# A change to a kernel

A Trainium2 kernel in Tile for eight cores. Each change is traced through the code before it is run; then its result is given, and at the end why.

## The reference

~~~python
import numpy as np
import jax
import jax.numpy as jnp
def _softmax(x, axis=-1):
    return jax.nn.softmax(x, axis=axis)
def _gelu(x):
    return jax.nn.gelu(x, approximate=True)
def _silu(x):
    return jax.nn.silu(x)
def _sigmoid(x):
    return jax.nn.sigmoid(x)
def _layernorm(x, axis=-1, eps=1e-05):
    m = jnp.mean(x, axis=axis, keepdims=True)
    v = jnp.var(x, axis=axis, keepdims=True)
    return (x - m) / jnp.sqrt(v + eps)
def _scatter_add(tgt, idx, src, axis=0):
    return tgt.at[idx].add(src)
def _segment_sum(src, seg, n):
    return jax.ops.segment_sum(src, seg, n)
kernel_name = 'mk_macaron_d1_jaxref_r4_499d14'
def setup_float32(seed: int=0):
    np.random.seed(seed)
    _w = jnp.asarray
    def _L0_attn_setup():
        import jax, jax.numpy as jnp
        import numpy as np
        from jax import lax
        D_MODEL = 256
        D_STATE = 64
        D_CONV = 4
        EXPAND = 2
        D_INNER = D_MODEL * EXPAND
        BATCH = 2
        T = 256
        EPS = 1e-05
        key = jax.random.key(0)
        ks = jax.random.split(key, 8)
        s = 0.02
        return {'x': jax.random.normal(ks[0], (BATCH, T, D_MODEL), jnp.float32), 'norm_w': jnp.ones((D_MODEL,), jnp.float32), 'norm_b': jnp.zeros((D_MODEL,), jnp.float32), 'Win': jax.random.normal(ks[1], (D_MODEL, 2 * D_INNER), jnp.float32) * s, 'conv_w': jax.random.normal(ks[2], (D_INNER, 1, D_CONV), jnp.float32) * s, 'conv_b': jnp.zeros((D_INNER,), jnp.float32), 'dt_w': jax.random.normal(ks[3], (D_INNER, D_INNER), jnp.float32) * s, 'dt_b': jnp.zeros((D_INNER,), jnp.float32), 'A_log': jnp.broadcast_to(jnp.log(jnp.arange(1, D_STATE + 1, dtype=jnp.float32))[None, :], (D_INNER, D_STATE)).copy(), 'D': jnp.ones((D_INNER,), jnp.float32), 'Bp': jax.random.normal(ks[4], (D_INNER, D_STATE), jnp.float32) * s, 'Cp': jax.random.normal(ks[5], (D_INNER, D_STATE), jnp.float32) * s, 'Wout': jax.random.normal(ks[6], (D_INNER, D_MODEL), jnp.float32) * s}
    _L0_attn_in = _L0_attn_setup()
    def _L0_ffn_setup():
        import jax, jax.numpy as jnp
        import numpy as np
        INT4_QMAX = 7.0
        def simulate_quantize_int4(w):
            scale = jnp.max(jnp.abs(w)) / INT4_QMAX
            q = jnp.clip(jnp.round(w / scale), -8.0, 7.0)
            return q * scale
        key = jax.random.key(0)
        k_x, k_w, k_bias, k_a, k_b = jax.random.split(key, 5)
        d_in, features, rank = (256, 256, 16)
        x = jax.random.normal(k_x, (4, 2048, d_in), dtype=jnp.float32)
        kernel = jax.random.normal(k_w, (d_in, features), dtype=jnp.float32)
        bias = jax.random.normal(k_bias, (features,), dtype=jnp.float32)
        a = jax.random.normal(k_a, (d_in, rank), dtype=jnp.float32) * (1.0 / np.sqrt(d_in))
        b = jax.random.normal(k_b, (rank, features), dtype=jnp.float32) * 0.01
        return {'x': x, 'kernel': kernel, 'bias': bias, 'a': a, 'b': b}
    _L0_ffn_in = _L0_ffn_setup()
    _d = {'L0_attn_x': _L0_attn_in['x'], 'L0_attn_norm_w': _L0_attn_in['norm_w'], 'L0_attn_norm_b': _L0_attn_in['norm_b'], 'L0_attn_Win': _L0_attn_in['Win'], 'L0_attn_conv_w': _L0_attn_in['conv_w'], 'L0_attn_conv_b': _L0_attn_in['conv_b'], 'L0_attn_dt_w': _L0_attn_in['dt_w'], 'L0_attn_dt_b': _L0_attn_in['dt_b'], 'L0_attn_A_log': _L0_attn_in['A_log'], 'L0_attn_D': _L0_attn_in['D'], 'L0_attn_Bp': _L0_attn_in['Bp'], 'L0_attn_Cp': _L0_attn_in['Cp'], 'L0_attn_Wout': _L0_attn_in['Wout'], 'L0_ffn_kernel': _L0_ffn_in['kernel'], 'L0_ffn_bias': _L0_ffn_in['bias'], 'L0_ffn_a': _L0_ffn_in['a'], 'L0_ffn_b': _L0_ffn_in['b']}
    _x0 = _d['L0_attn_x']
    _d['L0_attn_x'] = jax.random.normal(jax.random.fold_in(jax.random.key(0), 1), (16, 512, 256), dtype=_x0.dtype)
    del _x0
    return _d
def reference_float32(L0_attn_x, L0_attn_norm_w, L0_attn_norm_b, L0_attn_Win, L0_attn_conv_w, L0_attn_conv_b, L0_attn_dt_w, L0_attn_dt_b, L0_attn_A_log, L0_attn_D, L0_attn_Bp, L0_attn_Cp, L0_attn_Wout, L0_ffn_kernel, L0_ffn_bias, L0_ffn_a, L0_ffn_b):
    def _L0_attn_ref(x, norm_w, norm_b, Win, conv_w, conv_b, dt_w, dt_b, A_log, D, Bp, Cp, Wout):
        import jax, jax.numpy as jnp
        import numpy as np
        from jax import lax
        D_MODEL = 256
        D_STATE = 64
        D_CONV = 4
        EXPAND = 2
        D_INNER = D_MODEL * EXPAND
        BATCH = 2
        T = 256
        EPS = 1e-05
        B_sz, T_len, _ = x.shape
        mu = jnp.mean(x, -1, keepdims=True)
        var = jnp.mean(jnp.square(x - mu), -1, keepdims=True)
        h = (x - mu) * lax.rsqrt(var + EPS) * norm_w + norm_b
        xz = h @ Win
        x_ssm, z = jnp.split(xz, 2, axis=-1)
        xc = jnp.pad(x_ssm, ((0, 0), (D_CONV - 1, 0), (0, 0))).transpose(0, 2, 1)
        xconv = lax.conv_general_dilated(xc, conv_w, (1,), 'VALID', dimension_numbers=('NCH', 'OIH', 'NCH'), feature_group_count=D_INNER)
        x_ssm = jax.nn.silu(xconv.transpose(0, 2, 1) + conv_b)
        dt = jax.nn.softplus(x_ssm @ dt_w + dt_b)
        A = -jnp.exp(A_log)
        Bt = x_ssm @ Bp
        Ct = x_ssm @ Cp
        def step(state, inp):
            x_t, dt_t, B_t, C_t = inp
            dA = jnp.exp(dt_t[:, :, None] * A[None])
            state = state * dA + (dt_t * x_t)[:, :, None] * B_t[:, None, :]
            y_t = jnp.einsum('bds,bs->bd', state, C_t)
            return (state, y_t)
        state0 = jnp.zeros((B_sz, D_INNER, D_STATE), x.dtype)
        xs = (x_ssm.transpose(1, 0, 2), dt.transpose(1, 0, 2), Bt.transpose(1, 0, 2), Ct.transpose(1, 0, 2))
        _, ys = lax.scan(step, state0, xs)
        y = ys.transpose(1, 0, 2)
        y = y + x_ssm * D[None, None, :]
        y = y * jax.nn.silu(z)
        return x + y @ Wout
    def _L0_ffn_ref(x, kernel, bias, a, b):
        import jax, jax.numpy as jnp
        import numpy as np
        INT4_QMAX = 7.0
        def simulate_quantize_int4(w):
            scale = jnp.max(jnp.abs(w)) / INT4_QMAX
            q = jnp.clip(jnp.round(w / scale), -8.0, 7.0)
            return q * scale
        w = simulate_quantize_int4(kernel)
        y = jnp.einsum('bsd,df->bsf', x, w) + bias
        lora = jnp.einsum('bsr,rf->bsf', jnp.einsum('bsd,dr->bsr', x, a), b)
        return y + lora
    x = L0_attn_x
    x = x + 0.5 * _L0_ffn_ref(_layernorm(x, axis=-1), L0_ffn_kernel, L0_ffn_bias, L0_ffn_a, L0_ffn_b)
    x = x + _L0_attn_ref(_layernorm(x, axis=-1), L0_attn_norm_w, L0_attn_norm_b, L0_attn_Win, L0_attn_conv_w, L0_attn_conv_b, L0_attn_dt_w, L0_attn_dt_b, L0_attn_A_log, L0_attn_D, L0_attn_Bp, L0_attn_Cp, L0_attn_Wout)
    x = x + 0.5 * _L0_ffn_ref(_layernorm(x, axis=-1), L0_ffn_kernel, L0_ffn_bias, L0_ffn_a, L0_ffn_b)
    return x
_drawn_inputs = setup_float32
def setup_float32(seed=0):
    import zlib
    import numpy as np
    out = dict(_drawn_inputs(seed))
    spreads = {'L0_attn_norm_w': (1.0, 0.6),
     'L0_attn_norm_b': (0.0, 0.8),
     'L0_attn_conv_b': (0.0, 0.8),
     'L0_attn_dt_b': (0.0, 0.8),
     'L0_attn_D': (1.0, 0.6)}
    factors = {'L0_attn_Win': 8.0,
     'L0_attn_conv_w': 8.0,
     'L0_attn_dt_w': 8.0,
     'L0_attn_A_log': 8.0,
     'L0_attn_Bp': 8.0,
     'L0_attn_Cp': 8.0,
     'L0_attn_Wout': 8.0,
     'L0_ffn_a': 8.0,
     'L0_ffn_b': 8.0}
    for name, (base, spread) in spreads.items():
        noise = np.random.default_rng([zlib.crc32(name.encode()), seed]).standard_normal(out[name].shape)
        drawn = base * np.exp(spread * noise) if base else spread * noise
        out[name] = jnp.asarray(drawn.astype(out[name].dtype))
    for name, factor in factors.items():
        out[name] = (out[name] * factor).astype(out[name].dtype)
    return out
def setup_inputs():
    return {k: jnp.asarray(v).astype(jnp.bfloat16) for k, v in setup_float32(0).items()}
def reference(**inputs):
    out = reference_float32(**{k: v.astype(jnp.float32) for k, v in inputs.items()})
    return jax.tree.map(lambda v: v.astype(jnp.bfloat16), out)
~~~

## The kernel

This version passes the check below.

~~~python
from contextlib import ExitStack
from concourse import bass, mybir
BF = mybir.dt.bfloat16
F32 = mybir.dt.float32
I32 = mybir.dt.int32
ALU = mybir.AluOpType
AF = mybir.ActivationFunctionType
ET = mybir.EngineType
AX = mybir.AxisListType
P = 128
NB = 2
T = 512
NT = NB * T
DM = 256
DI = 512
NS = 64
NJ = 8
TB = 32
NBLK = T // TB
NQ = TB // 8
SL = 512 // TB
PIECES = (171, 171, 170)
OFFS = (0, 171, 342, 512)
EPS = 1e-5
MAGIC = 12582912.0
HALF = (slice(0, 64), slice(64, 128))
def input_shard_spec():
    return {"L0_attn_x": (("core_a", "core_b", "hbm"), None, None)}
def kernel(tc, ins, outs):
    nc = tc.nc
    V, S, G, PE = nc.vector, nc.scalar, nc.gpsimd, nc.tensor
    x = ins["L0_attn_x"]
    w = {k[len("L0_attn_"):] if k.startswith("L0_attn_") else k[len("L0_"):]: v for k, v in ins.items()}
    out = outs[0]
    with ExitStack() as top:
        cp = top.enter_context(tc.sbuf_pool(name="const", bufs=1))
        ident = cp.tile([P, P], BF, name="ident")
        id64 = cp.tile([P, 64], BF, name="id64")
        perm = cp.tile([P, P], BF, name="perm")
        mask16 = cp.tile([P, SL], BF, name="mask16")
        negh = cp.tile([P, NJ], F32, name="negh")
        V.memset(negh[:], -0.5)
        ones = cp.tile([1, P], BF, name="ones")
        weff = cp.tile([P, 2, DM], BF, name="weff")
        hbias = cp.tile([1, DM], BF, name="hbias")
        wout = cp.tile([P, 4, DM], BF, name="wout")
        x1 = cp.tile([P, NJ, DM], F32, name="x1")
        winz = cp.tile([P, 2, DI], BF, name="winz")
        xnT = [cp.tile([P, 2, 4, P], BF, name=f"xnT{jh}") for jh in range(2)]
        hT = [t[:].rearrange("p k j c -> p k (j c)") for t in xnT]
        szT = cp.tile([P, 4, NT], BF, name="szT")
        xsDT = cp.tile([P, 4, NT], BF, name="xsDT")
        uts = [cp.tile([P, DI], BF, name=f"u{j}") for j in range(NJ)]
        bct = cp.tile([P, NJ, 2 * NS], BF, name="bct")
        cb = cp.tile([P, NJ], F32, name="cb")
        ct = cp.tile([P, T], BF, name="ct")
        dtS = cp.tile([P, 8, T], BF, name="dtS")
        aw = cp.tile([P, 8, NQ, NS], BF, name="aw")
        cw = [cp.tile([P, 32, 64], BF, name=f"cw{h}") for h in range(2)]
        def diag_from(dst, n, base, cm, step):
            G.affine_select(out=dst, in_=dst, compare_op=ALU.not_equal, fill=1.0, base=base,
                            pattern=[[step, n]], channel_multiplier=cm)
        ep = top.enter_context(tc.sbuf_pool(name="decay", bufs=2))
        dp = top.enter_context(tc.sbuf_pool(name="dd", bufs=2))
        bp = top.enter_context(tc.sbuf_pool(name="bwin", bufs=3))
        cbp = top.enter_context(tc.sbuf_pool(name="cbd", bufs=2))
        bwin, dds, es, ys, cbds = {}, {}, {}, {}, {}
        def prep_half(hb, eng):
            j, hh = divmod(hb, 2)
            bw = bp.tile([P, 32, 64], BF, name="bw")
            eng.tensor_tensor(bw[:], id64[:, hh * 32:hh * 32 + 32].unsqueeze(2).to_broadcast([P, 32, 64]),
                              bct[:, j, 0:NS].unsqueeze(1).to_broadcast([P, 32, 64]), ALU.mult)
            bwin[hb] = bw
        def prep_cw(hb, eng):
            hh = hb % 2
            flat = cw[hh][:].rearrange("p a b -> p (a b)")
            dst = bass.AP(flat.tensor, flat.offset + 32 * hh, [list(flat.ap[0]), [65, 32]])
            eng.tensor_copy(dst, ct[:, hb * 32:hb * 32 + 32])
        def prep_cb(j, eng):
            c = cbp.tile([P, 64], BF, name="cbd")
            eng.tensor_scalar(c[:], id64[:], cb[:, j:j + 1], None, ALU.mult)
            cbds[j] = c
        def prep_dd(k, eng, mask):
            dd = dp.tile([P, 8, SL, TB], BF, name="dd")
            for e in range(8):
                eng.tensor_tensor(dd[:, e], mask, dtS[:, e, k * TB:(k + 1) * TB].unsqueeze(1).to_broadcast([P, SL, TB]), ALU.mult)
            dds[k] = dd
        with ExitStack() as work:
            ap = work.enter_context(tc.psum_pool(name="a", bufs=2))
            def decay_unit(k, i):
                if i == 0:
                    es[k] = ep.tile([P, TB, DI], BF, name="E")
                e, q = divmod(i, NQ)
                a = ap.tile([P, SL, TB], F32, name="a")
                for s in range(2):
                    PE.matmul(a[HALF[s]], lhsT=aw[HALF[1 - s], e, q, :], rhs=dds[k][HALF[1 - s], e],
                              start=True, stop=True, skip_group_check=True)
                d0 = e * 64 + q * SL
                S.activation(es[k][:, :, d0:d0 + SL].rearrange("p t d -> p d t"), a[:], AF.Exp)
            with ExitStack() as pre:
                pp = pre.enter_context(tc.sbuf_pool(name="pre", bufs=1))
                psT = pre.enter_context(tc.psum_pool(name="psT", bufs=2))
                psM = pre.enter_context(tc.psum_pool(name="psM", bufs=4))
                xa = [pp.tile([P, 4, DM], BF, name=f"xa{jh}") for jh in range(2)]
                def load_x(jh):
                    for b in range(NB):
                        nc.sync.dma_start(out=xa[jh][HALF[b]],
                                          in_=x[b, jh * 256:(jh + 1) * 256].rearrange("(j t) m -> t j m", t=64))
                kw = pp.tile([P, 2, DM], BF, name="kw")
                S.dma_start(out=kw[:], in_=w["ffn_kernel"][:, :].rearrange("(k p) f -> p k f", p=P))
                load_x(0)
                la = pp.tile([P, 2, 16], BF, name="la")
                S.dma_start(out=la[:], in_=w["ffn_a"][:, :].rearrange("(k p) f -> p k f", p=P))
                lb = pp.tile([16, DM], BF, name="lb")
                S.dma_start(out=lb[:], in_=w["ffn_b"][:, :])
                bias_raw = pp.tile([1, DM], BF, name="bias_raw")
                S.dma_start(out=bias_raw[:], in_=w["ffn_bias"][:].unsqueeze(0))
                win = pp.tile([P, 2, DI], BF, name="win")
                winr = w["Win"][:, :].rearrange("(k p) f -> p k f", p=P)
                nc.sync.dma_start(out=win[:], in_=winr[:, :, 0:DI])
                load_x(1)
                al = pp.tile([P, 8, NS], BF, name="al")
                for h in range(2):
                    S.dma_start(out=al[HALF[h]], in_=w["A_log"][:, :].rearrange("(k p) f -> p k f", p=64))
                vr = pp.tile([16, P], BF, name="vr")
                for i, nm in enumerate(("conv_b", "dt_b", "D")):
                    nc.sync.dma_start(out=vr[4 * i:4 * i + 4, :], in_=w[nm][:].rearrange("(k p) -> k p", p=P))
                nc.sync.dma_start(out=vr[12:14, :], in_=w["norm_w"][:].rearrange("(k p) -> k p", p=P))
                nc.sync.dma_start(out=vr[14:16, :], in_=w["norm_b"][:].rearrange("(k p) -> k p", p=P))
                cvr = pp.tile([4, P * 4], BF, name="cvr")
                nc.sync.dma_start(out=cvr[:], in_=w["conv_w"][:, 0, :].rearrange("(k p) f -> k (p f)", p=P))
                dtw = pp.tile([P, 4, DI], BF, name="dtw")
                nc.sync.dma_start(out=dtw[:], in_=w["dt_w"][:, :].rearrange("(k p) f -> p k f", p=P))
                bcw = pp.tile([P, 4, 2 * NS], BF, name="bcw")
                nc.sync.dma_start(out=bcw[:, :, 0:NS], in_=w["Bp"][:, :].rearrange("(k p) f -> p k f", p=P))
                nc.sync.dma_start(out=bcw[:, :, NS:2 * NS], in_=w["Cp"][:, :].rearrange("(k p) f -> p k f", p=P))
                nc.sync.dma_start(out=winz[:], in_=winr[:, :, DI:2 * DI])
                nc.sync.dma_start(out=wout[:], in_=w["Wout"][:, :].rearrange("(k p) f -> p k f", p=P))
                vv = pp.tile([P, 32], F32, name="vv")
                am = pp.tile([P, 1], F32, name="am")
                amb = pp.tile([P, 1], BF, name="amb")
                g1 = pp.tile([1, 1], F32, name="g1")
                g1b = pp.tile([1, 1], BF, name="g1b")
                laT = pp.tile([16, 2, P], BF, name="laT")
                sc = pp.tile([P, 8], F32, name="sc")
                mx, s0, shi, slo, inv, nh, nl, rr = (sc[:, i:i + 1] for i in range(8))
                qc = pp.tile([P, 2 * DM], F32, name="qc")
                qd = pp.tile([P, 2 * DM], F32, name="qd")
                mq = pp.tile([P, NQ], F32, name="mq")
                mfull = pp.tile([P, SL, TB], BF, name="mfull")
                warm = pp.tile([P, 1], F32, name="warm")
                st = pp.tile([P, NJ, 6], F32, name="st")
                mv = pp.tile([P, NJ, 2], F32, name="mv")
                rs = pp.tile([P, NJ], F32, name="rs")
                xn = [pp.tile([P, 4, DM], BF, name=f"xn{jh}") for jh in range(2)]
                st2 = pp.tile([P, NJ, 6], F32, name="st2")
                mv2 = pp.tile([P, NJ, 2], F32, name="mv2")
                rs2 = pp.tile([P, NJ], F32, name="rs2")
                dg = pp.tile([P, 4, 4, P], BF, name="dg")
                xp = [pp.tile([P, 4, NB, 259], BF, name=f"xp{jh}") for jh in range(2)]
                xsT = xsDT
                dtT = [pp.tile([P, 4, 512], BF, name=f"dtT{jh}") for jh in range(2)]
                af = dtT[1][:].rearrange("p d t -> p (d t)")[:, 0:1024].bitcast(F32).rearrange("p (k s) -> p k s", k=8)
                bcp = qc[:].rearrange("p (j s) -> p j s", j=NJ)
                kwf = kw[:].rearrange("p k f -> p (k f)")
                def tok(jh):
                    return slice(jh * 512, (jh + 1) * 512)
                def split_b(ap):
                    return ap.rearrange("p (j b t) -> p j b t", b=NB, t=64)
                def ln1_stats(jh, jjs):
                    for jj in jjs:
                        j = jh * 4 + jj
                        V.bn_stats(st[:, j, :], xa[jh][:, jj, :])
                        V.bn_aggr(mv[:, j, :], st[:, j, :])
                def ln1_rs(jh):
                    r = slice(jh * 4, jh * 4 + 4)
                    V.tensor_scalar(rs[:, r], mv[:, r, 1], EPS, None, ALU.add)
                    G.tensor_tensor(rs[:, r], rs[:, r], negh[:, r], ALU.pow)
                def ln1_apply(jh):
                    pt = psT.tile([P, 1024], BF, name="pt")
                    for jj in range(4):
                        j = jh * 4 + jj
                        V.tensor_scalar(xn[jh][:, jj, :], xa[jh][:, jj, :], mv[:, j, 0:1], rs[:, j:j + 1], ALU.subtract, ALU.mult)
                        for k in range(2):
                            PE.transpose(pt[:, (k * 4 + jj) * P:(k * 4 + jj + 1) * P], xn[jh][:, jj, k * P:(k + 1) * P], ident[:])
                    S.activation(xnT[jh][:], pt[:].rearrange("p (k j c) -> p k j c", k=2, j=4), AF.Copy)
                def split(hi, lo, src):
                    V.tensor_single_scalar(hi.bitcast(I32), src.bitcast(I32), -4096, ALU.bitwise_and)
                    V.tensor_sub(lo, src, hi)
                def ffn1(jh, jp):
                    pm = psM.tile([P, 512], F32, name="pm")
                    for i in range(2):
                        jj = jp * 2 + i
                        o = pm[:, i * DM:(i + 1) * DM]
                        PE.matmul(o, lhsT=ident[:], rhs=xa[jh][:, jj, :], start=True, stop=False)
                        PE.matmul(o, lhsT=ones[:], rhs=hbias[:], start=False, stop=False)
                        for k in range(2):
                            PE.matmul(o, lhsT=xnT[jh][:, k, jj, :], rhs=weff[:, k, :], start=False, stop=(k == 1))
                    j = jh * 4 + jp * 2
                    S.activation(x1[:, j:j + 2, :], pm[:].rearrange("p (j f) -> p j f", j=2), AF.Copy)
                    return pm
                def ln2_stats(jh, jp, pm):
                    j0 = jh * 4 + jp * 2
                    for j in range(j0, j0 + 2):
                        V.bn_stats(st2[:, j, :], pm[:, (j - j0) * DM:(j - j0 + 1) * DM])
                    for j in range(j0, j0 + 2):
                        V.bn_aggr(mv2[:, j, :], st2[:, j, :])
                    r = slice(j0, j0 + 2)
                    V.tensor_scalar(rs2[:, r], mv2[:, r, 1], 1.0 + EPS, EPS * EPS, ALU.mult, ALU.add)
                    G.tensor_tensor(rs2[:, r], rs2[:, r], negh[:, r], ALU.pow)
                pts = {}
                def ln2_apply(jh):
                    pt = psT.tile([P, 1024], BF, name="pt")
                    for jj in range(4):
                        j = jh * 4 + jj
                        V.tensor_scalar(xn[jh][:, jj, :], x1[:, j, :], mv2[:, j, 0:1], rs2[:, j:j + 1], ALU.subtract, ALU.mult)
                        for k in range(2):
                            PE.transpose(pt[:, (k * 4 + jj) * P:(k * 4 + jj + 1) * P], xn[jh][:, jj, k * P:(k + 1) * P], ident[:])
                    pts[jh] = pt
                def ln2_close(jh):
                    pt = pts[jh]
                    S.activation(hT[jh][:, 0, :], pt[:, 0:512], AF.Identity, scale=vv[:, 12:13], bias=vv[:, 14:15])
                    V.tensor_scalar(hT[jh][:, 1, :], pt[:, 512:1024], vv[:, 13:14], vv[:, 15:16], ALU.mult, ALU.add)
                def inproj(jh):
                    for d in range(4):
                        pm = psM.tile([P, 512], F32, name="pm")
                        for k in range(2):
                            PE.matmul(pm[:], lhsT=win[:, k, d * P:(d + 1) * P], rhs=hT[jh][:, k, :], start=(k == 0), stop=(k == 1))
                        dst = xp[jh][:, d, :, 3:259].rearrange("p b (j t) -> p j b t", t=64)
                        if d % 2 == 0:
                            V.tensor_copy(dst, split_b(pm[:]))
                        else:
                            S.activation(dst, split_b(pm[:]), AF.Copy)
                    if jh == 0:
                        G.tensor_copy(xp[1][:, :, :, 0:3], xp[0][:, :, :, 256:259])
                def conv(jh, ds):
                    for d in ds:
                        pm = psM.tile([P, 512], F32, name="pm")
                        for k in range(4):
                            PE.matmul(pm[:], lhsT=dg[:, d, k, :],
                                      rhs=xp[jh][:, d, :, k:k + 256].rearrange("p b (j t) -> p j b t", t=64),
                                      start=(k == 0), stop=(k == 3))
                        S.activation(xsT[:, d, tok(jh)], pm[:], AF.Silu, bias=vv[:, d:d + 1])
                def dtproj(jh):
                    for d in range(4):
                        pm = psM.tile([P, 512], F32, name="pm")
                        for k in range(4):
                            PE.matmul(pm[:], lhsT=dtw[:, k, d * P:(d + 1) * P], rhs=xsT[:, k, tok(jh)], start=(k == 0), stop=(k == 3))
                        S.activation(dtT[jh][:, d, :], pm[:], AF.Softplus, bias=vv[:, 4 + d:5 + d])
                def dt_by_state(jh, eng):
                    for b in range(NB):
                        for g in range(2):
                            eng.tensor_copy(dtS[HALF[1 - b], g::2, jh * 256:(jh + 1) * 256].rearrange("p d (j t) -> p d j t", t=64),
                                            dtT[jh][HALF[g], :, :].rearrange("p d (j b t) -> p d j b t", b=NB, t=64)[:, :, :, b, :])
                def make_u(jh, eng):
                    eng.tensor_tensor(dtT[jh][:], dtT[jh][:], xsT[:, :, tok(jh)], ALU.mult)
                def u_by_token(jh, jj):
                    pt = psT.tile([P, 1024], BF, name="pt")
                    for d in range(4):
                        PE.transpose(pt[:, d * P:(d + 1) * P], dtT[jh][:, d, jj * P:(jj + 1) * P], ident[:])
                    V.tensor_copy(uts[jh * 4 + jj][:], pt[:, 0:DI])
                def make_bc(jh):
                    pm = psM.tile([P, 512], F32, name="pm")
                    for jj in range(4):
                        j = jh * 4 + jj
                        for k in range(4):
                            PE.matmul(pm[:, jj * P:(jj + 1) * P], lhsT=xsT[:, k, j * P:(j + 1) * P], rhs=bcw[:, k, :],
                                      start=(k == 0), stop=(k == 3))
                    V.tensor_copy(bct[:, jh * 4:jh * 4 + 4, :], pm[:].rearrange("p (j f) -> p j f", j=4))
                    pm = psM.tile([P, 512], F32, name="pm")
                    for b in range(NB):
                        for k in range(4):
                            PE.matmul(pm[HALF[b], 0:256], lhsT=bcw[:, k, NS:2 * NS], rhs=split_b(xsT[:, k, tok(jh)])[:, :, b, :],
                                      start=(k == 0), stop=(k == 3))
                    V.tensor_copy(ct[:, jh * 256:(jh + 1) * 256], pm[:, 0:256])
                def make_cb(jh):
                    js = slice(jh * 4, jh * 4 + 4)
                    V.tensor_mul(bcp[:, js], bct[:, js, 0:NS], bct[:, js, NS:2 * NS])
                    V.tensor_reduce(out=cb[:, js], in_=bcp[:, js], axis=AX.X, op=ALU.add)
                def filler(n):
                    pm = psM.tile([P, 512], F32, name="pm")
                    for _ in range(n):
                        PE.matmul(pm[:], lhsT=ident[:], rhs=win[:, 0, 0:512], start=True, stop=True)
                with tc.manual_schedule(engines={ET.PE, ET.DVE, ET.Activation, ET.Pool}):
                    V.memset(ones[:], 1.0)
                    V.memset(xp[0][:, :, :, 0:3], 0.0)
                    V.memset(warm[:], 0.0)
                    G.memset(ident[:], 0.0)
                    diag_from(ident[:], P, 0, 1, -1)
                    G.memset(id64[:], 0.0)
                    diag_from(id64[:], 64, 0, 1, -1)
                    diag_from(id64[:], 64, -64, 1, -1)
                    V.tensor_reduce(out=am[:], in_=kwf, axis=AX.X, op=ALU.max, apply_absolute_value=True)
                    V.tensor_copy(amb[:], am[:])
                    pt = psT.tile([P, 1024], BF, name="pt")
                    PE.transpose(pt[0:1, 0:P], amb[:], ident[:])
                    ln1_stats(0, (0, 1))
                    V.reduce_max(out=g1[:], in_=pt[0:1, 0:P], axis=AX.X)
                    V.tensor_copy(g1b[:], g1[:])
                    pm = psM.tile([P, 512], F32, name="pm")
                    PE.matmul(pm[:, 0:1], lhsT=ones[:], rhs=g1b[:], start=True, stop=True)
                    ln1_stats(0, (2, 3))
                    ln1_rs(0)
                    pt = psT.tile([P, 1024], BF, name="pt")
                    for k in range(2):
                        PE.transpose(pt[0:16, k * P:(k + 1) * P], la[:, k, :], ident[:])
                    S.activation(laT[:], pt[0:16, 0:2 * P].rearrange("p (k f) -> p k f", k=2), AF.Copy, scale=0.5)
                    pl = psM.tile([P, 512], F32, name="pm")
                    for k in range(2):
                        PE.matmul(pl[:, k * DM:(k + 1) * DM], lhsT=laT[:, k, :], rhs=lb[:], start=True, stop=True)
                    V.tensor_copy(mx, pm[:, 0:1])
                    V.tensor_scalar(s0, mx, 1.0 / 7.0, None, ALU.mult)
                    split(shi, slo, s0)
                    V.scalar_tensor_tensor(rr, shi, -7.0, mx, ALU.mult, ALU.add)
                    V.scalar_tensor_tensor(rr, slo, -7.0, rr, ALU.mult, ALU.add)
                    V.scalar_tensor_tensor(s0, rr, 1.0 / 7.0, s0, ALU.mult, ALU.add)
                    V.reciprocal(inv, s0)
                    V.tensor_scalar(qc[:], kwf, inv, -0.5, ALU.mult, ALU.add)
                    ln1_apply(0)
                    split(shi, slo, s0)
                    V.tensor_scalar(nh, shi, -1.0, None, ALU.mult)
                    V.tensor_scalar(nl, slo, -1.0, None, ALU.mult)
                    V.tensor_scalar(rr, s0, 0.5, None, ALU.mult)
                    V.tensor_scalar(qc[:], qc[:], MAGIC, MAGIC, ALU.add, ALU.subtract)
                    V.tensor_scalar(qc[:], qc[:], 0.5, None, ALU.add)
                    V.scalar_tensor_tensor(qd[:], qc[:], nh, kwf, ALU.mult, ALU.add)
                    V.scalar_tensor_tensor(qd[:], qc[:], nl, qd[:], ALU.mult, ALU.add)
                    V.scalar_tensor_tensor(qd[:], qd[:], inv, qc[:], ALU.mult, ALU.add)
                    V.tensor_scalar(qd[:], qd[:], MAGIC, MAGIC, ALU.add, ALU.subtract)
                    V.tensor_scalar(qd[:], qd[:], -8.0, 7.0, ALU.max, ALU.min)
                    V.scalar_tensor_tensor(weff[:].rearrange("p k f -> p (k f)"), qd[:], rr, pl[:], ALU.mult, ALU.add)
                    pt = psT.tile([P, 1024], BF, name="pt")
                    PE.transpose(pt[:, 0:16], vr[:], ident[0:16, 0:16])
                    for f in range(4):
                        PE.transpose(pt[:, 16 + 4 * f:20 + 4 * f], cvr[:].rearrange("k (p f) -> k p f", f=4)[:, :, f], ident[0:4, 0:4])
                    S.activation(hbias[:], bias_raw[:], AF.Copy, scale=0.5)
                    S.activation(vv[:], pt[:, 0:32], AF.Copy)
                    S.activation(af, al[:], AF.Exp)
                    S.activation(warm[:], warm[:], AF.Silu)
                    def taps(d):
                        for k in range(4):
                            S.activation(dg[:, d, k, :], ident[:], AF.Copy, scale=vv[:, 16 + 4 * k + d:17 + 4 * k + d])
                    taps(0)
                    taps(1)
                    G.memset(perm[:], 0.0)
                    diag_from(perm[:], P, -64, 1, -1)
                    diag_from(perm[:], P, 64, 1, -1)
                    filler(9)
                    pma = ffn1(0, 0)
                    pmb = ffn1(0, 1)
                    taps(2)
                    taps(3)
                    filler(4)
                    ln1_stats(1, (0, 1, 2, 3))
                    ln2_stats(0, 0, pma)
                    ln2_stats(0, 1, pmb)
                    ln1_rs(1)
                    ln2_apply(0)
                    ln1_apply(1)
                    ln2_close(0)
                    filler(3)
                    inproj(0)
                    pma = ffn1(1, 0)
                    pmb = ffn1(1, 1)
                    ln2_stats(1, 0, pma)
                    ln2_stats(1, 1, pmb)
                    conv(0, (0, 1, 2))
                    ln2_apply(1)
                    ln2_close(1)
                    conv(0, (3,))
                    inproj(1)
                    for h in range(2):
                        G.memset(cw[h][:], 0.0)
                    V.tensor_add(mask16[:], id64[:, 0:16], id64[:, 16:32])
                    for q in range(2, 4):
                        V.tensor_add(mask16[:], mask16[:], id64[:, q * 16:(q + 1) * 16])
                    G.tensor_copy(mfull[:], mask16[:].unsqueeze(2).to_broadcast([P, SL, TB]))
                    V.tensor_reduce(out=mq[:], in_=id64[:].rearrange("p (q r) -> p q r", r=SL), axis=AX.X, op=ALU.add)
                    for q in range(NQ):
                        V.tensor_scalar(aw[:, :, q, :], af, mq[:, q:q + 1], -1.0, ALU.mult, ALU.mult)
                    conv(1, range(4))
                    dtproj(0)
                    dt_by_state(0, V)
                    prep_dd(0, V, mfull[:])
                    make_bc(0)
                    prep_half(0, G)
                    dtproj(1)
                    make_u(0, V)
                    prep_cw(0, V)
                    make_cb(0)
                    prep_cb(0, V)
                    dt_by_state(1, V)
                    todo = iter(range(8 * NQ))
                    def units(n):
                        for _ in range(n):
                            decay_unit(0, next(todo))
                    units(2)
                    u_by_token(0, 0)
                    units(2)
                    u_by_token(0, 1)
                    make_u(1, V)
                    units(2)
                    u_by_token(0, 2)
                    units(2)
                    u_by_token(0, 3)
                    prep_dd(1, G, mask16[:].unsqueeze(2).to_broadcast([P, SL, TB]))
                    units(2)
                    for jj in range(4):
                        u_by_token(1, jj)
                        units(2)
                    make_bc(1)
                    make_cb(1)
                    prep_half(1, G)
                    units(2)
                    for d in range(4):
                        V.tensor_scalar(xsT[:, d, :], xsT[:, d, :], vv[:, 8 + d:9 + d], None, ALU.mult)
                    units(8 * NQ - 20)
            with ExitStack() as scan:
                gp = scan.enter_context(tc.sbuf_pool(name="g", bufs=4))
                hp = scan.enter_context(tc.psum_pool(name="h", bufs=4))
                yp = scan.enter_context(tc.psum_pool(name="y", bufs=2))
                def outer(t, p):
                    h = hp.tile([P, 512], F32, name="h")
                    n = PIECES[p]
                    for s in range(2):
                        PE.matmul(h[HALF[s], :n], lhsT=bwin[t // 32][HALF[s], t % 32, :],
                                  rhs=uts[t // 64][HALF[s], OFFS[p]:OFFS[p + 1]],
                                  start=True, stop=(t == 0), skip_group_check=True)
                    return h
                def ymm(t, g):
                    j = t // 64
                    if t % 64 == 0:
                        ys[j] = yp.tile([P, DI], F32, name="y")
                        for s in range(2):
                            PE.matmul(ys[j][HALF[1 - s], :], lhsT=cbds[j][HALF[s], :], rhs=uts[j][HALF[s], :],
                                      start=True, stop=False, skip_group_check=True)
                    if g is not None:
                        for s in range(2):
                            PE.matmul(ys[j][HALF[1 - s], :], lhsT=cw[(t // 32) % 2][HALF[s], t % 32, :], rhs=g[HALF[s], :],
                                      start=False, stop=(t % 64 == 63), skip_group_check=True)
                    if t % 64 == 63:
                        S.activation(uts[j][:], ys[j][:], AF.Copy)
                with tc.manual_schedule(engines={ET.PE, ET.DVE, ET.Activation, ET.Pool}):
                    hs = [outer(0, p) for p in range(3)]
                    nxt = outer(1, 0)
                    gprev = None
                    for t in range(1, T):
                        k, r = divmod(t, TB)
                        g = gp.tile([P, DI], BF, name="g")
                        for p in range(3):
                            n = PIECES[p]
                            V.tensor_tensor(g[:, OFFS[p]:OFFS[p + 1]], hs[p][:, :n], es[k][:, r, OFFS[p]:OFFS[p + 1]], ALU.mult)
                            if t < T - 1:
                                h = nxt
                                for s in range(2):
                                    PE.matmul(h[HALF[s], :n], lhsT=id64[HALF[s], :], rhs=g[HALF[s], OFFS[p]:OFFS[p + 1]],
                                              start=False, stop=True, skip_group_check=True)
                                hs[p] = h
                                tn, pn = (t, p + 1) if p < 2 else (t + 1, 0)
                                if tn < T - 1:
                                    nxt = outer(tn, pn)
                            if p == 0:
                                ymm(t - 1, gprev)
                            if p == 1 and k + 1 < NBLK:
                                if k > 0 or r < TB - 1:
                                    decay_unit(k + 1, r if k > 0 else r - 1)
                                else:
                                    decay_unit(1, r - 1)
                                    decay_unit(1, r)
                        if r == 2 and k + 1 < NBLK:
                            prep_cw(k + 1, G)
                        if r == 2:
                            if k + 2 < NBLK:
                                prep_dd(k + 2, G, mask16[:].unsqueeze(2).to_broadcast([P, SL, TB]))
                                prep_half(k + 2, G)
                                if k % 2 == 0:
                                    prep_cb((k + 2) // 2, G)
                        if t >= T - TB + 2 and t < T - TB + 18 and t % 2 == 0:
                            jh, d = divmod((t - (T - TB + 2)) // 2, 4)
                            a = ap.tile([P, 512], F32, name="a")
                            for kk in range(2):
                                PE.matmul(a[:], lhsT=winz[:, kk, d * P:(d + 1) * P], rhs=hT[jh][:, kk, :], start=(kk == 0), stop=(kk == 1))
                            S.activation(szT[:, d, jh * 512:(jh + 1) * 512], a[:], AF.Silu)
                        gprev = g
                    ymm(T - 1, gprev)
        with ExitStack() as post:
            qp = post.enter_context(tc.sbuf_pool(name="post", bufs=4))
            qs = post.enter_context(tc.sbuf_pool(name="posts", bufs=1))
            psA = post.enter_context(tc.psum_pool(name="psA", bufs=2))
            psB = post.enter_context(tc.psum_pool(name="psB", bufs=2))
            psC = post.enter_context(tc.psum_pool(name="psC", bufs=2))
            psD = post.enter_context(tc.psum_pool(name="psD", bufs=2))
            SEND = ((0, 1), (2, 3), (4, 5), (6,), (7,))
            mine = [qs.tile([P, len(js), DM], BF, name=f"mine{i}") for i, js in enumerate(SEND)]
            every = [qs.tile([P, 8, len(js) * DM], BF, name=f"every{i}") for i, js in enumerate(SEND)]
            yas, obs, x2s, x2ns, mvs = {}, {}, {}, {}, {}
            def s_gate(j):
                ya = psA.tile([P, 4, P], F32, name="ya")
                for d in range(4):
                    PE.matmul(ya[:, d, :], lhsT=uts[j][:, d * P:(d + 1) * P], rhs=perm[:], start=True, stop=False)
                    PE.matmul(ya[:, d, :], lhsT=ident[:], rhs=xsDT[:, d, j * P:(j + 1) * P], start=False, stop=True)
                yg = qp.tile([P, 4, P], BF, name="yg")
                V.tensor_tensor(yg[:], ya[:], szT[:, :, j * P:(j + 1) * P], ALU.mult)
                ob = psB.tile([P, DM], F32, name="ob")
                for d in range(4):
                    PE.matmul(ob[:], lhsT=yg[:, d, :], rhs=wout[:, d, :], start=(d == 0), stop=(d == 3))
                obs[j] = ob
            def s_norm(j):
                x2 = qp.tile([P, DM], F32, name="x2")
                V.tensor_add(x2[:], obs[j][:], x1[:, j, :])
                st3 = qp.tile([P, 6], F32, name="st3")
                mv3 = qp.tile([P, 2], F32, name="mv3")
                rs3 = qp.tile([P, 1], F32, name="rs3")
                V.bn_stats(st3[:], x2[:])
                V.bn_aggr(mv3[:], st3[:])
                V.tensor_scalar(rs3[:], mv3[:, 1:2], EPS, None, ALU.add)
                G.tensor_tensor(rs3[:], rs3[:], negh[:, 0:1], ALU.pow)
                x2s[j] = x2
                mvs[j] = (mv3, rs3)
            def s_ffn(j):
                mv3, rs3 = mvs[j]
                x2n = qp.tile([P, DM], BF, name="x2n")
                nm3 = qp.tile([P, 1], F32, name="nm3")
                V.scalar_tensor_tensor(nm3[:], mv3[:, 0:1], -1.0, rs3[:], ALU.mult, ALU.mult)
                S.activation(x2n[:], x2s[j][:], AF.Identity, bias=nm3[:], scale=rs3[:])
                pt = psC.tile([P, 2, P], BF, name="ptc")
                for k in range(2):
                    PE.transpose(pt[:, k, :], x2n[:, k * P:(k + 1) * P], ident[:])
                x2T = qp.tile([P, 2, P], BF, name="x2T")
                S.activation(x2T[:], pt[:], AF.Copy)
                pf = psD.tile([P, DM], F32, name="pf")
                PE.matmul(pf[:], lhsT=ones[:], rhs=hbias[:], start=True, stop=False)
                for k in range(2):
                    PE.matmul(pf[:], lhsT=x2T[:, k, :], rhs=weff[:, k, :], start=False, stop=(k == 1))
                yas[j] = pf
            def s_out(j):
                i = next(i for i, js in enumerate(SEND) if j in js)
                V.tensor_add(mine[i][:, j - SEND[i][0], :], yas[j][:], x2s[j][:])
                return i if j == SEND[i][-1] else None
            with tc.collective(replica_groups=[list(range(8))], shared_outs=[e[:] for e in every], sems=len(SEND)) as cc:
                sent = []
                def send(i):
                    cc.remote_dma_broadcast_einops(every[i][:], mine[i][:].rearrange("p j f -> p (j f)"), remote_sem=cc.sems[i],
                                                   repeat="R p f -> S p R f")
                def receive(i):
                    cc.wait_inc(cc.sems[i], 16, acquire=[every[i][:]])
                    for jj, j in enumerate(SEND[i]):
                        for b in range(NB):
                            eng = nc.sync if b == 0 else S
                            eng.dma_start(out=out[b::2, j * 64:(j + 1) * 64, :].rearrange("r t m -> t r m"),
                                          in_=every[i][HALF[b], :, jj * DM:(jj + 1) * DM])
                for step in range(NJ + 3):
                    if 3 <= step:
                        i = s_out(step - 3)
                        if i is not None:
                            send(i)
                    if 2 <= step < NJ + 2:
                        s_ffn(step - 2)
                    if 1 <= step < NJ + 1:
                        s_norm(step - 1)
                    if step < NJ:
                        s_gate(step)
                for i in range(len(SEND)):
                    receive(i)
~~~

## The check

Each version is built for the chip and then run in the instruction-level simulator with its race detector on. The run must end, and the outputs must be finite and agree with the reference within bounds. A version can fail by a data race, a semaphore race, a deadlock, NaN or inf, wrong values, a read of memory that it has not written, or a refusal by the build. The simulator fills memory that was never written with NaN and refuses most reads of bytes that still belong to an earlier tile. Tile gives a tile its slot at its first write; tiles of one tag take their slots in the order in which the code first writes them, while other ready work may be reordered; a deadlock over slots is found when the kernel is built.

## Change 1, to the kernel above

~~~diff
--- before.py
+++ after.py
@@ -87,11 +87,14 @@
             dds[k] = dd
         with ExitStack() as work:
             ap = work.enter_context(tc.psum_pool(name="a", bufs=2))
-            def decay_unit(k, i):
+            def decay_unit(k, i, pool=None):
                 if i == 0:
                     es[k] = ep.tile([P, TB, DI], BF, name="E")
                 e, q = divmod(i, NQ)
-                a = ap.tile([P, SL, TB], F32, name="a")
+                if pool is None:
+                    a = ap.tile([P, SL, TB], F32, name="a")
+                else:
+                    a = pool.tile([P, 512], F32, name="pm")[:].rearrange("p (d t) -> p d t", t=TB)
                 for s in range(2):
                     PE.matmul(a[HALF[s]], lhsT=aw[HALF[1 - s], e, q, :], rhs=dds[k][HALF[1 - s], e],
                               start=True, stop=True, skip_group_check=True)
@@ -393,8 +396,14 @@
                     todo = iter(range(8 * NQ))
                     def units(n):
                         for _ in range(n):
-                            decay_unit(0, next(todo))
-                    units(2)
+                            i = next(todo)
+                            decay_unit(0, i, psM if i % 3 else None)
+                    def zproj(jh, d):
+                        pt = psT.tile([P, 512], F32, name="pt")
+                        for k in range(2):
+                            PE.matmul(pt[:], lhsT=winz[:, k, d * P:(d + 1) * P], rhs=hT[jh][:, k, :], start=(k == 0), stop=(k == 1))
+                        V.tensor_copy(szT[:, d, tok(jh)], pt[:])
+                    units(4)
                     u_by_token(0, 0)
                     units(2)
                     u_by_token(0, 1)
@@ -404,17 +413,20 @@
                     units(2)
                     u_by_token(0, 3)
                     prep_dd(1, G, mask16[:].unsqueeze(2).to_broadcast([P, SL, TB]))
-                    units(2)
                     for jj in range(4):
+                        units(2)
                         u_by_token(1, jj)
-                        units(2)
                     make_bc(1)
                     make_cb(1)
                     prep_half(1, G)
-                    units(2)
+                    for jh in range(2):
+                        for d in range(4):
+                            zproj(jh, d)
+                            if d % 2:
+                                units(3)
                     for d in range(4):
                         V.tensor_scalar(xsT[:, d, :], xsT[:, d, :], vv[:, 8 + d:9 + d], None, ALU.mult)
-                    units(8 * NQ - 20)
+                    units(8 * NQ - 30)
             with ExitStack() as scan:
                 gp = scan.enter_context(tc.sbuf_pool(name="g", bufs=4))
                 hp = scan.enter_context(tc.psum_pool(name="h", bufs=4))
@@ -427,13 +439,13 @@
                                   rhs=uts[t // 64][HALF[s], OFFS[p]:OFFS[p + 1]],
                                   start=True, stop=(t == 0), skip_group_check=True)
                     return h
+                def open_y(j):
+                    ys[j] = yp.tile([P, DI], F32, name="y")
+                    for s in range(2):
+                        PE.matmul(ys[j][HALF[1 - s], :], lhsT=cbds[j][HALF[s], :], rhs=uts[j][HALF[s], :],
+                                  start=True, stop=False, skip_group_check=True)
                 def ymm(t, g):
                     j = t // 64
-                    if t % 64 == 0:
-                        ys[j] = yp.tile([P, DI], F32, name="y")
-                        for s in range(2):
-                            PE.matmul(ys[j][HALF[1 - s], :], lhsT=cbds[j][HALF[s], :], rhs=uts[j][HALF[s], :],
-                                      start=True, stop=False, skip_group_check=True)
                     if g is not None:
                         for s in range(2):
                             PE.matmul(ys[j][HALF[1 - s], :], lhsT=cw[(t // 32) % 2][HALF[s], t % 32, :], rhs=g[HALF[s], :],
@@ -441,6 +453,7 @@
                     if t % 64 == 63:
                         S.activation(uts[j][:], ys[j][:], AF.Copy)
                 with tc.manual_schedule(engines={ET.PE, ET.DVE, ET.Activation, ET.Pool}):
+                    open_y(0)
                     hs = [outer(0, p) for p in range(3)]
                     nxt = outer(1, 0)
                     gprev = None
@@ -461,6 +474,13 @@
                                     nxt = outer(tn, pn)
                             if p == 0:
                                 ymm(t - 1, gprev)
+                            if p == 2 and t % 64 == 52 and t < T - 64:
+                                open_y(t // 64 + 1)
+                            if p == 1 and k + 1 == NBLK:
+                                a = ap.tile([P, 512], F32, name="a")
+                                for s in range(2):
+                                    PE.matmul(a[HALF[s]], lhsT=aw[HALF[1 - s], 0, 0, :], rhs=szT[HALF[1 - s], 0, 0:512],
+                                              start=True, stop=True, skip_group_check=True)
                             if p == 1 and k + 1 < NBLK:
                                 if k > 0 or r < TB - 1:
                                     decay_unit(k + 1, r if k > 0 else r - 1)
@@ -477,10 +497,8 @@
                                     prep_cb((k + 2) // 2, G)
                         if t >= T - TB + 2 and t < T - TB + 18 and t % 2 == 0:
                             jh, d = divmod((t - (T - TB + 2)) // 2, 4)
-                            a = ap.tile([P, 512], F32, name="a")
-                            for kk in range(2):
-                                PE.matmul(a[:], lhsT=winz[:, kk, d * P:(d + 1) * P], rhs=hT[jh][:, kk, :], start=(kk == 0), stop=(kk == 1))
-                            S.activation(szT[:, d, jh * 512:(jh + 1) * 512], a[:], AF.Silu)
+                            c = szT[:, d, jh * 512:(jh + 1) * 512]
+                            S.activation(c, c, AF.Silu)
                         gprev = g
                     ymm(T - 1, gprev)
         with ExitStack() as post:
~~~

### Trace

1. Hunks in diff order.
 - `decay_unit` gains `pool`. With a pool it takes a `pm` tile of `psM` ([P, 512] F32, one bank) viewed as [P, 16, 32].
 - `units` draws `i` and sends `i % 3 != 0` to `psM`. New `zproj` writes `szT` from a `pt` tile of `psT` ([P, 512] F32). The first batch is `units(4)`.
 - `units(2)` moves before each `u_by_token(1, jj)`, eight `zproj` calls come with `units(3)` after odd `d`, and the tail is `units(8 * NQ - 30)`.
 - `open_y(j)` takes the opening of `ys[j]` out of `ymm`. `open_y(0)` runs first in the scan.
 - In the loop, `open_y(t // 64 + 1)` runs at `t % 64 == 52`, and unread matmuls into tag `a` run in the last block.
 - The late z projection becomes an in-place Silu on `szT`.

2. Unit count. NQ = 32 // 8 = 4, so there are 32 units. The batches are 4, 2, 2, 2 = 10, then 4 × 2 = 18, then two halves × two odd `d` × 3 = 30, then 32 − 30 = 2, making 32. The iterator is neither overrun nor left short, so every (e, q) column of `es[0]` is written. `i == 0` still allocates `E` and goes to `ap`, because 0 % 3 is 0.

3. Shape of the pooled `a`. 512 columns with t = 32 give d = 16 = SL. `a[HALF[s]]` is [64, 16, 32], the same shape as `dds[k][HALF[1 - s], e]`. Slicing a rearranged view is already how `hT[jh][:, 0, :]` works. The two halves cover all 128 partitions and 512 columns, so `S.activation(..., a[:], AF.Exp)` reads only bytes written through this tile.

4. Can the extra `pm` and `pt` tiles deadlock? PSUM in the pre phase is a 2 + psT 2 + psM 4 = 8 banks, unchanged. `zproj`'s F32 tile is 2048 bytes per partition, as is [P, 1024] BF, so slot size stays the same. The four engines keep written order. Each new `pm` is read by one ACT instruction written directly after its matmuls, and each new `pt` by one VectorE copy written directly after its matmuls. No earlier tile is held across them: `pma`, `pmb` and `pts[jh]` had their last readers long before, and `make_bc`'s two `pm` tiles are each copied out at once. Every slot wait therefore points to an instruction earlier in the text, and no cycle forms.

5. `zproj` inputs. `winz` is filled by a DMA in the pre phase. `hT[0]` and `hT[1]` are last written by `ln2_close(0)` and `ln2_close(1)`, both before `inproj(1)`; `xnT` is a const tile that nothing overwrites afterwards. The product uses the same `lhsT` and `rhs` as the removed matmuls, so the token order in `szT` is unchanged. The eight calls write d = 0..3 over `tok(0)` and `tok(1)`, all of [P, 4, 1024]. VectorE reads one PSUM operand and writes bf16 to SBUF, which is legal.

6. Is Silu applied to each piece exactly once? T − TB + 2 = 482 and even t below 498 give 482, 484, ..., 496, eight trips. (t − 482) // 2 runs 0..7 and divmod by 4 gives every (jh, d). Input and output are the same bf16 elements with unit step, elementwise on one ACT instruction. The extra rounding of z to bf16 before Silu is about 2^-9 relative, on a value that is rounded to bf16 after Silu anyway and then enters a bf16 product. The wrong-values suspicion rests only on this small rounding and does not carry.

7. Moved units and their sources. The first four decay units come after `prep_dd(0, ...)` and the `aw` loop. `u_by_token(1, jj)` still follows `make_u(1, V)`. `prep_dd(1, G, ...)` follows `dt_by_state(1, V)` and takes the second `dd` slot. The scaling of `xsT` by D still follows `make_bc(1)`, its last unscaled reader, and `make_u`. All read-before-overwrite relations keep their order in the text, and Tile adds the waits.

8. `open_y(0)`. It reads `cbds[0]` from `prep_cb(0, V)` and `uts[0]` from `u_by_token(0, 0)`, both in the pre phase. `ymm(0, None)` at t = 1 now does nothing; at t = 2, p = 0, `ymm(1, g)` adds to `ys[0]`, which is open.

9. Later openings. t % 64 == 52 with t < 448 gives 52, 116, ..., 436, opening j = 1..7. The first `ymm` of j = 1 is `ymm(64, g)` at loop t = 65, after t = 52. `ymm(448, g)` runs at t = 449, after 436. No j is missing or opened twice.

10. Sources and slots for those. `prep_cb((k + 2) // 2, G)` at r == 2, k even: t = 2 makes cb 1, t = 66 makes cb 2, t = 386 makes cb 7, each before its opening. `cbds[2]` reuses `cbds[0]`'s slot, whose only reader was `open_y(0)`. For `ys`, j = 2 at t = 116 needs the slot of `ys[0]`, released by the ACT copy issued in `ymm(63)` at t = 64. j = 7 at 436 needs `ys[5]`'s slot, whose copy is issued at t = 384. Two slots suffice.

11. Could the early opening clear `ys[j]`'s accumulation? The Trainium skill's PSUM page says a `first_mm` matmul clears written-bits over its own 2 KiB bank and the quadrants it writes. `ys[j + 1]` is [P, 512] F32, a full other bank, so `ys[j]` keeps its bits. Within the new bank the two starts go to disjoint 64-partition halves. Later `ymm` matmuls use the same row half for the same output half.

12. Does the early read of `uts[j + 1]` see y instead of u? `S.activation(uts[j][:], ys[j][:], AF.Copy)` for that j is issued only after `ymm(64j + 63)`, so at t = 64j − 12 the tile still holds u. That closes it.

13. The unread matmuls. k + 1 == NBLK means k = 15, t = 480..511, 32 pairs; `decay_unit` runs only for k + 1 < NBLK, so the branches exclude each other. `aw[HALF[1 - s], 0, 0, :]` is [64, 64] and `szT[HALF[1 - s], 0, 0:512]` is [64, 512], with equal start partitions, out [64, 512] F32. `szT[:, 0, 0:512]` was written by `zproj(0, 0)`. At t = 482 the Silu overwrites exactly this region after the p = 1 read; Tile records write-after-read, then read-after-write at t = 483. Either value is finite, and nothing reads `a`.

14. Slot reuse without a reader: consecutive `a` tiles in one slot are in order on the PE queue. The skill's PSUM page makes different row tiles of one tiling mode that write one bank × quadrant at the same time an error. Here s = 0 always pairs row half 1 with output half 0, and s = 1 the reverse, the same pairing as `decay_unit`. A quadrant therefore always sees the same row tile, and the last `decay_unit` tiles have ACT readers before release. In the post phase the next users of a bank are full 128-row matmuls, which need the same row groups; the tensor engine page says matmuls start and end in program order.

15. Weighing. The counts close (32 units, 8 Silu pieces, 7 later openings), the PSUM total stays at 8 banks, and all slot waits point backwards. The riskiest new access is the in-place Silu on `szT` between PE reads of the same bytes; it closes because `szT` is a Tile tile whose accesses are tracked, and `zproj` fills it completely beforehand. The forecast is that the version passes, with a small remainder for the reader-less `a` tiles.

Verdict before the run: it passes the check (chance of passing: 90 in 100).

### Result

The version passed the check.

## Why change 1 passed

A near version gave wrong values:

~~~text
AssertionError: relative error 8.820274e-01 > 2e-2
assert 0.8820273589697407 < 0.02
~~~

From that version to this one:

~~~diff
--- before.py
+++ after.py
@@ -440,10 +440,8 @@
                                   start=True, stop=(t == 0), skip_group_check=True)
                     return h
-                def open_y(j, c):
-                    if c == 0:
-                        ys[j] = yp.tile([P, DI], F32, name="y")
-                    n = slice(c * 128, (c + 1) * 128)
+                def open_y(j):
+                    ys[j] = yp.tile([P, DI], F32, name="y")
                     for s in range(2):
-                        PE.matmul(ys[j][HALF[1 - s], n], lhsT=cbds[j][HALF[s], :], rhs=uts[j][HALF[s], n],
+                        PE.matmul(ys[j][HALF[1 - s], :], lhsT=cbds[j][HALF[s], :], rhs=uts[j][HALF[s], :],
                                   start=True, stop=False, skip_group_check=True)
                 def ymm(t, g):
@@ -456,6 +454,5 @@
                         S.activation(uts[j][:], ys[j][:], AF.Copy)
                 with tc.manual_schedule(engines={ET.PE, ET.DVE, ET.Activation, ET.Pool}):
-                    for c in range(4):
-                        open_y(0, c)
+                    open_y(0)
                     hs = [outer(0, p) for p in range(3)]
                     nxt = outer(1, 0)
@@ -478,6 +475,6 @@
                             if p == 0:
                                 ymm(t - 1, gprev)
-                            if p == 2 and t % 64 >= 52 and t % 2 == 0 and t % 64 < 60 and t < T - 64:
-                                open_y(t // 64 + 1, (t % 64 - 52) // 2)
+                            if p == 2 and t % 64 == 52 and t < T - 64:
+                                open_y(t // 64 + 1)
                             if p == 1 and k + 1 == NBLK:
                                 a = ap.tile([P, 512], F32, name="a")
~~~

The easiest place to break is the opening of `ys[j]`. Its seed `cbds[j]` × `uts[j]` must survive until the `ymm` matmuls add to it with `start=False`.

The deciding rule is from the Trainium skill's PSUM page: a starting matmul clears the written-bits of its whole 2 KiB bank over the quadrants it writes, whichever columns it covers, and keeps the data. A later non-starting matmul overwrites where the bit is clear.

`ys[j]` is [P, 512] F32, one bank. Here `open_y(j)` issues one start per 64-partition half over all 512 columns. The two starts touch different quadrants, so neither clears the other's bits, and every column's bit is set when `ymm` first adds.

The near version opened the same bank in four 128-column pieces, each with `start=True`. The starts for c = 1, 2, 3 cleared the bits of the earlier pieces, so only the last piece kept its bits. The first accumulating `ymm` then overwrote columns 0 to 383, and the seed was lost in three quarters of each `ys[j]`. The values stayed finite, which fits "relative error 8.820274e-01 > 2e-2". The message names no tile; the attribution rests on the differing lines, which are only these.

The trace in hindsight. The forecast was right. Step 11 decided it: one start per half, so the bits stay set.

One step is false. Step 14 says "In the post phase the next users of a bank are full 128-row matmuls", but `pf` opens with `lhsT=ones[:]`, and `ones` is [1, P], a single row. Which bank `pf` inherits is not printed, so that part of the step was a guess. The counts recomputed (32 units, eight Silu pieces, seven later openings at t = 52 to 436) agree with the code.

The result settles the doubts over the extra rounding of z (in the simulator) and the slots (when the kernel is built). The reader-less `a` tiles on a chip are not run.

To carry over. When the opening of a PSUM accumulation is moved or cut into column pieces, count the starting matmuls per bank and quadrant. Each one clears the written-bits of the whole bank there, so pieces opened earlier are overwritten by the next non-starting matmul on their columns.
